# A change to a kernel

A Trainium2 kernel in Tile. Each change is traced through the code before it is run; then its result is given, and at the end why.

## The inputs

From the reference program:

~~~python
kernel_name = 'mk_gnn_preln_d1_gnn_r8_e49cb8'
_drawn_inputs = setup_inputs
def setup_inputs(seed: int=0):
    np.random.seed(seed)
    _w = jnp.asarray
    def _rec_inputs():
        import jax
        import jax.numpy as jnp
        _gk = jax.random.key(seed)
        x = -0.0003713 + 1 * jax.random.normal(jax.random.fold_in(_gk, 1), (6250, 256), jnp.float32)
        src = jax.random.randint(jax.random.fold_in(_gk, 2), (100000,), 0, 6250, jnp.int32)
        dst = jax.random.randint(jax.random.fold_in(_gk, 3), (100000,), 0, 6250, jnp.int32)
        _o = jnp.argsort(dst, stable=True)
        src = src[_o]
        dst = dst[_o]
        return (x, src, dst)
    x, src, dst = _rec_inputs()
    def _L0_gnn_setup():
        import jax, jax.numpy as jnp
        import numpy as np
        N = 6250
        E = 100000
        C = 256
        NOUT = 64
        NL = 4
        def _glorot(key, shape):
            fan_in, fan_out = (shape[-2], shape[-1])
            lim = np.sqrt(6.0 / (fan_in + fan_out)).astype(np.float32)
            return jax.random.uniform(key, shape, jnp.float32, -lim, lim)
        key = jax.random.key(seed)
        ks = jax.random.split(key, 16)
        inp = {'x': jax.random.normal(ks[0], (N, C), jnp.float32), 'src': jax.random.randint(ks[1], (E,), 0, N, jnp.int32), 'dst': jax.random.randint(ks[2], (E,), 0, N, jnp.int32), 'W1s': _glorot(ks[3], (NL - 1, C, C)), 'b1s': jax.random.normal(ks[4], (NL - 1, C), jnp.float32) * 0.01, 'W2s': _glorot(ks[5], (NL - 1, C, C)), 'b2s': jax.random.normal(ks[6], (NL - 1, C), jnp.float32) * 0.01, 'W3s': _glorot(ks[7], (NL - 1, C, C)), 'b3s': jax.random.normal(ks[8], (NL - 1, C), jnp.float32) * 0.01, 'cW1': _glorot(ks[9], (C, C)), 'cb1': jax.random.normal(ks[10], (C,), jnp.float32) * 0.01, 'cW2': _glorot(ks[11], (C, NOUT)), 'cb2': jax.random.normal(ks[12], (NOUT,), jnp.float32) * 0.01, 'cW3': _glorot(ks[13], (NOUT, C)), 'cb3': jax.random.normal(ks[14], (C,), jnp.float32) * 0.01}
        return inp
    _L0_gnn_all = _L0_gnn_setup()
    _L0_gnn_in = {k: v for k, v in _L0_gnn_all.items() if k in ('W1s', 'b1s', 'W2s', 'b2s', 'W3s', 'b3s', 'cW1', 'cb1', 'cW2', 'cb2', 'cW3', 'cb3')}
    del _L0_gnn_all
    return {'x': x, 'src': src, 'dst': dst, 'L0_gnn_W1s': _L0_gnn_in['W1s'], 'L0_gnn_b1s': _L0_gnn_in['b1s'], 'L0_gnn_W2s': _L0_gnn_in['W2s'], 'L0_gnn_b2s': _L0_gnn_in['b2s'], 'L0_gnn_W3s': _L0_gnn_in['W3s'], 'L0_gnn_b3s': _L0_gnn_in['b3s'], 'L0_gnn_cW1': _L0_gnn_in['cW1'], 'L0_gnn_cb1': _L0_gnn_in['cb1'], 'L0_gnn_cW2': _L0_gnn_in['cW2'], 'L0_gnn_cb2': _L0_gnn_in['cb2'], 'L0_gnn_cW3': _L0_gnn_in['cW3'], 'L0_gnn_cb3': _L0_gnn_in['cb3']}
def setup_inputs(seed=0):
    import zlib
    import numpy as np
    out = dict(_drawn_inputs(seed))
    spreads = {}
    factors = {'x': 36.531,
     'L0_gnn_b1s': 64.0,
     'L0_gnn_b2s': 39.015,
     'L0_gnn_b3s': 29.823,
     'L0_gnn_cb1': 200.0,
     'L0_gnn_cb2': 200.0,
     'L0_gnn_cb3': 200.0}
    for name, (base, spread) in spreads.items():
        noise = np.random.default_rng([zlib.crc32(name.encode()), seed]).standard_normal(out[name].shape)
        drawn = base * np.exp(spread * noise) if base else spread * noise
        out[name] = jnp.asarray(drawn.astype(out[name].dtype))
    for name, factor in factors.items():
        out[name] = (out[name] * factor).astype(out[name].dtype)
    return out
~~~

## The kernel

This version passes the check below. Parts that the changes do not touch are left out, as marked.

~~~python
import math
from contextlib import ExitStack
import concourse.bass as bass
import concourse.tile as tile
from concourse import mybir
from concourse.masks import make_identity
from concourse._compat import with_exitstack
F32 = mybir.dt.float32
I32 = mybir.dt.int32
U8 = mybir.dt.uint8
F32R = mybir.dt.float32r
BF16 = mybir.dt.bfloat16
AF = mybir.ActivationFunctionType
OP = mybir.AluOpType
PSUM = bass.MemoryType.PSUM
DRAM = bass.MemoryType.DRAM
P = 128
# ... lines 18 to 47 left out
):
    nc = tc.nc
    N, C = x.shape
    (E,) = src.shape
    NLAYER = W1s.shape[0]
    NOUT = cW2.shape[1]
    EPS = 1e-5
    KC = C // P
    NT = -(-N // P)
    LAST = N - (NT - 1) * P
    EC = -(-E // P)
    NB = NT + 1
# ... lines 60 to 65 left out
    const = ctx.enter_context(tc.tile_pool(name="const", bufs=1))
    dram = ctx.enter_context(tc.tile_pool(name="dram", bufs=1, space=DRAM))
# ... lines 68 to 70 left out
    nc.gpsimd.iota(iota_lo, pattern=[[1, P]], base=0, channel_multiplier=0,
                   allow_small_or_imprecise_dtypes=True)
# ... lines 73 to 80 left out
    slots = dram.tile([P * NSLOT, 1], I32, name="slots")
# ... lines 82 to 120 left out
    with tc.tile_pool(name="prep", bufs=1) as prep, tc.tile_pool(
        name="norm", bufs=2
    ) as norm, tc.tile_pool(
        name="prep_ps", bufs=2, space=PSUM
    ) as pps, tc.tile_pool(name="prep_ps1", bufs=1, space=PSUM) as pps1:
# ... lines 126 to 146 left out
        hi = prep.tile([P, EC], F32, name="hi")
# ... lines 148 to 158 left out
        nc.gpsimd.iota(before_i, pattern=[[1, P]], base=0, channel_multiplier=-1)
        before = prep.tile([P, P], F32, name="before")
        nc.vector.tensor_scalar(before, before_i, 0.0, None, op0=OP.is_gt)
        iota_t = prep.tile([P, NSLOT], F32, name="iota_t")
        nc.gpsimd.iota(iota_t, pattern=[[1, NSLOT]], base=0, channel_multiplier=0,
                       allow_small_or_imprecise_dtypes=True)
# ... lines 165 to 174 left out
        tiles = prep.tile([P, NB], F32, name="tiles")
# ... lines 176 to 178 left out
        base = prep.tile([P, NB], F32, name="base")
# ... lines 180 to 182 left out
        nc.tensor.matmul(prior, before, cnt, start=True, stop=True)
# ... lines 184 to 197 left out
        for s in range(0, NSLOT, 512):
            w = min(512, NSLOT - s)
            row = pps1.tile([1, 512], F32, name="row")
# ... lines 201 to 205 left out
        for b in range(NB):
            run = pps.tile([P, EC], F32, name="run")
# ... lines 208 to 210 left out
        slot = prep.tile([P, EC], I32, name="slot")
# ... lines 212 to 214 left out
        nc.vector.tensor_scalar(slot, slot, 7, None, op0=OP.arith_shift_right)
        addr = prep.tile([P, EC], I32, name="addr")
        nc.vector.scalar_tensor_tensor(addr, lane, float(NSLOT), slot, op0=OP.mult, op1=OP.add)
        scatters = []
        for c in range(EC):
            st = nc.gpsimd.indirect_dma_start(
                out=slots[:, :],
                out_offset=bass.IndirectOffsetOnAxis(ap=addr[:, c:c + 1], axis=0),
# ... lines 223 to 229 left out
        held = prep.tile([P, NSLOT], I32, name="held")
# ... lines 231 to 237 left out
        nc.vector.tensor_scalar(idx, held, 7, None, op0=OP.arith_shift_right)
# ... lines 239 to 270 left out
    work = ctx.enter_context(tc.tile_pool(name="work", bufs=2))
    gath = ctx.enter_context(tc.tile_pool(name="gath", bufs=24))
    hots = ctx.enter_context(tc.tile_pool(name="hots", bufs=AHEAD + 4))
    ps_e = ctx.enter_context(tc.tile_pool(name="ps_e", bufs=3, space=PSUM))
    ps_m = ctx.enter_context(tc.tile_pool(name="ps_m", bufs=5, space=PSUM))
    def aggregate(table):
        rows, hot, at = {}, {}, {}
        def ready(j):
            rows[j] = gath.tile([P, C], F32, name="rows")
# ... lines 280 to 285 left out
        with tc.manual_schedule(engines={mybir.EngineType.DVE}):
            for j in range(AHEAD):
                ready(j)
            for j in range(NTILE):
                if j % GR == 0:
                    _, at = nc.values_load_multi_w_load_instructions(
# ... lines 292 to 305 left out
            ps = ps_m.tile([P, GN * P], F32, name="ps")
# ... lines 307 to 317 left out
                ps = ps_m.tile([P, GN * P], F32, name="ps")
# ... lines 319 to 331 left out
                ps = ps_m.tile([P, 2, C], F32, name="ps")
# ... lines 333 to 383 left out
):
    nc = tc.nc
    N, C = x.shape
    (E,) = src.shape
    NLAYER = W1s.shape[0]
    NOUT = cW2.shape[1]
    EPS = 1e-5
    KC = C // P
    NT = -(-N // P)
    LAST = N - (NT - 1) * P
    GD = 4
    NSUB = 2 * NT
    GSUB = 64 // GD
    HW = NT * GD
    STEP = 64
    assert NT <= STEP and STEP * GD <= 256
    W = 512
    AHEAD = 3
    BATCH = 4
    EB = -(-E // P)
    NEAR = 11 * P
    EC = 892
    FULL = 112
    SLOTS, KR, PAD = 32, 64, P
    assert NSUB < P and FULL * EC < E <= FULL * EC + EC + 1
    NS = 24
    U = NT - NS
    caps = reach(E, N, NS)
# ... lines 412 to 415 left out
    wide = [(b, 4) for b in range(0, 24, 4)] + [(24, 3), (27, 3)]
    final = [(b, 4) for b in range(4, 32, 4)] + [(0, 4)]
    panels = [early] + [wide] * (NLAYER - 1) + [final]
    BUILT, FIRST = len(seq), early[0][1]
    nodes_of = [[(15, 4), (11, 4), (7, 4), (4, 3), (1, 3), (0, 1)]] * NLAYER + [
        [(13, 4), (9, 4), (5, 4), (1, 4), (0, 1)]]
    KS = [sum(n for _, n in g) for g in nodes_of]
# ... lines 423 to 429 stand in the diff
    assert max(caps[:max(KS)]) < SLOTS and max(caps[:NS - 1]) < SLOTS
    starts_of, wide_of, end_of = {}, {}, 0
    for b0, n in nodes_of[0]:
        for b in range(b0, b0 + n):
            starts_of[b], wide_of[b] = end_of, caps[b0 + n - 1]
            end_of += wide_of[b]
    def column(slot):
        kind, b = seq[slot]
        return b - NS if kind == "u" else U + NS - 1 - b
    const = ctx.enter_context(tc.tile_pool(name="const", bufs=1))
    dram = ctx.enter_context(tc.tile_pool(name="dram", bufs=1, space=DRAM))
    ps_g = ctx.enter_context(tc.tile_pool(name="ps_g", bufs=1, space=PSUM))
    ps_m = ctx.enter_context(tc.tile_pool(name="ps_m", bufs=2, space=PSUM))
    XY = const.tile([P, NT, 2 * C], F32R, name="XY")
# ... lines 444 to 450 stand in the diff
    goal = const.tile([P, 2, NS], BF16, name="goal")
    V = 6
    what = const.tile([P, NS, V], BF16, name="what")
    ids = const.tile([P, NS], I32, name="ids")
    extra = const.tile([P, 2, BATCH], BF16, name="extra")
    limit = const.tile([P, NS], F32, name="limit")
    mark = const.tile([1, 4], F32, name="mark")
    cT, loT = clT[:, 0], clT[:, 1]
    colf = const.tile([P, P], F32, name="colf")
    cols = const.tile([P, HW], BF16, name="cols")
    lanes = const.tile([P, P], BF16, name="lanes")
    eps = const.tile([P, 1], F32, name="eps")
# ... lines 463 to 468 stand in the diff
    def rows_io(ap, t0, n, sb, load):
        whole = n if t0 + n < NT or LAST == P else n - 1
        got = []
        if whole:
            d = ap[t0 * P:(t0 + whole) * P, :].rearrange("(t p) c -> p t c", p=P)
            s = sb[:, :whole, :]
            got.append(nc.sync.dma_start(out=s if load else d, in_=d if load else s))
        if whole < n:
            for r0, r1 in ((0, LAST // 16 * 16), (LAST // 16 * 16, LAST)):
                d = ap[(t0 + whole) * P + r0:(t0 + whole) * P + r1, :]
                s = sb[r0:r1, whole, :]
                got.append(nc.sync.dma_start(out=s if load else d, in_=d if load else s))
# ... lines 481 to 489 left out
    def wrote(key, ins, scattered=False):
        for name, alone in written.setdefault(key, []):
            if scattered or alone:
                tc.declare_no_dep(ins.ins, name, reason="each row is written once")
        written[key].append((ins.ins.name, scattered))
    placing = [False]
    def place_rows(key, ap, b, sb):
# ... lines 497 to 499 left out
        got = nc.gpsimd.indirect_dma_start(
            out=ap, out_offset=bass.IndirectOffsetOnAxis(ap=ids[:, b:b + 1], axis=0),
# ... lines 502 to 508 left out
    def load_biases(pool):
        R = 3 * NLAYER + 2
        rows = pool.tile([R, C], F32, name="brows", bufs=1)
# ... lines 512 to 519 left out
        bias = const.tile([P, KC, R], F32, name="bias")
        def turn():
            ps = ps_m.tile([P, W], F32, name="ps")
# ... lines 523 to 527 left out
        return turn, ([bias[:, :, l] for l in range(n)],
                      [bias[:, :, n + l] for l in range(NLAYER)] + [bias[:, :, R - 1]],
                      [bias[:, :, n + NLAYER + l] for l in range(NLAYER)])
    def fused(pool, w3_aps, w1_aps):
        loaded = []
        def load(l):
            if l < NLAYER:
                loaded.append((load_w("w3", w3_aps[l], pool, nc.scalar, bufs=2),
# ... lines 536 to 538 left out
        yield
        for l in range(NLAYER):
            w3, w1 = loaded[l]
            w3t = pool.tile([P, KC, C], F32, name="w3t", bufs=1)
            for k in range(KC):
                ps = ps_m.tile([P, W], F32, name="ps")
# ... lines 545 to 547 left out
                nc.scalar.copy(w3t[:, k, :], ps[:, :C])
            b3b = pool.tile([P, KC, P], F32, name="b3b", bufs=1)
            nc.gpsimd.tensor_copy(b3b, b3[l][:, :, None].to_broadcast([P, KC, P]))
            yield
            w = pool.tile([P, KC + 1, C], F32, name="w31", bufs=1)
            for i in range(KC + 1):
                ps = ps_m.tile([P, W], F32, name="ps")
# ... lines 555 to 558 left out
                nc.scalar.copy(w[:, i, :], ps[:, :C])
            nc.sync.dma_start(out=w31d[l], in_=w.rearrange("p k c -> p (k c)"))
            load(l + 2)
            yield
    paced, asks = [], []
    def after(ins, reason, what=None):
        what = paced if what is None else what
        if what:
            tc.add_manual_dep(
                ins.ins, what[0],
                mybir.DependencyInfo(mybir.DependencyClass.Sync,
                                     mybir.DependencyReason.DATA),
                reason=reason,
# ... lines 572 to 580 stand in the diff
    def look(pool):
        firsts_i = pool.tile([1, EB], I32, name="near_i", bufs=1)
        with nc.allow_non_contiguous_dma(reason="each tile's first destination"):
            nc.sync.dma_start(out=firsts_i, in_=bass.AP(tensor=dst.tensor, offset=dst.offset,
                                                        ap=[[0, 1], [P, EB]]))
# ... lines 586 to 600 stand in the diff
        ones = pool.tile([P, P], F32, name="ones", bufs=1)
        nc.vector.memset(ones, 1.0)
        edge = pool.tile([P, GSUB + 1], F32, name="edge", bufs=1)
        nc.gpsimd.iota(edge, pattern=[[-GD, GSUB + 1]], base=0, channel_multiplier=0,
                       allow_small_or_imprecise_dtypes=True)
# ... lines 606 to 611 stand in the diff
            e0, e1 = h * (EB // 2), EB // 2 if h == 0 else EB
            ps = ps_m.tile([P, W], F32, name="ps")
            nc.tensor.matmul(ps[:NSUB, :e1 - e0], ones[0:1, :NSUB], firsts[:, e0:e1],
                             start=True, stop=True)
            nc.vector.tensor_scalar(junk[:NSUB, e0:e1], ps[:NSUB, :e1 - e0], low[:NSUB, 0:1], None,
                                    op0=OP.is_lt, op1=OP.add, accum_out=half[:NSUB, h:h + 1])
        nc.scalar.dma_start(out=padded[0:E].rearrange("(o e) -> o e", o=16),
                            in_=src.rearrange("(o e) -> o e", o=16))
        nc.scalar.dma_start(out=padded[E:E + KR].rearrange("(o e) -> o e", o=1),
                            in_=src[E - KR:E].rearrange("(o e) -> o e", o=1))
        at = pool.tile([P, 1], F32, name="at_f", bufs=1)
        nc.vector.tensor_tensor(at[:NSUB], half[:NSUB, 0:1], half[:NSUB, 1:2], OP.add)
        nc.vector.tensor_scalar(at[:NSUB], at[:NSUB], -1.0, float(P), op0=OP.add, op1=OP.mult)
        nc.vector.tensor_scalar(at[:NSUB], at[:NSUB], 0.0, float(E - NEAR), op0=OP.max, op1=OP.min)
        at_i = pool.tile([P, 1], I32, name="at_i", bufs=1)
        nc.vector.tensor_copy(at_i[:NSUB], at[:NSUB])
        near_i = pool.tile([P, NEAR], I32, name="near_i", bufs=1)
        nc.gpsimd.indirect_dma_start(
            out=near_i[:NSUB, :], out_offset=None, in_=dst.rearrange("(o e) -> o e", o=1),
            in_offset=bass.IndirectOffsetOnAxis(ap=at_i[:NSUB, 0:1], axis=1),
        )
        yield
        nc.gpsimd.iota(place, pattern=[[0, 1]], base=0, channel_multiplier=1,
                       allow_small_or_imprecise_dtypes=True)
        for b in range(NS):
            nc.gpsimd.memset(limit[:, b:b + 1], float(caps[b] if b < max(KS) else SLOTS - 1))
        node = pool.tile([P, GSUB], F32, name="node", bufs=1)
        nc.gpsimd.iota(node, pattern=[[STEP * GD, GSUB]], base=0, channel_multiplier=STEP * 64,
                       allow_small_or_imprecise_dtypes=True)
        yield
        near = pool.tile([P, NEAR], F32, name="near", bufs=1)
        nc.vector.tensor_scalar(near[:NSUB], near_i[:NSUB], low[:NSUB, 0:1], None, op0=OP.subtract)
# ... lines 644 to 657 stand in the diff
        nc.vector.tensor_scalar(first[:NSUB], less[:NSUB], at[:NSUB, 0:1], None, op0=OP.add)
# ... lines 659 to 669 stand in the diff
        nc.tensor.matmul(ps[:, :NS], whole[:NSUB, :], ident[:NSUB, 0:2 * NS:2],
                         start=True, stop=True)
        nc.scalar.copy(begins, ps[:, :NS])
        yield
# ... lines 674 to 691 stand in the diff
                    ps = ps_m.tile([P, W], F32, name="ps")
                    for k in range(4):
                        nc.tensor.transpose(ps[:, k * NSUB:(k + 1) * NSUB], t[:NSUB, i + k, :],
                                            ident[:NSUB, :NSUB])
# ... lines 696 to 702 stand in the diff
        down = pool.tile([P, EC], F32, name="near", bufs=1)
        nc.vector.tensor_tensor(down, run[:, 1:EC + 1], run[:, :EC], OP.is_lt)
        nc.vector.tensor_reduce(wrong[:, 0:1], down, axis=mybir.AxisListType.X, op=OP.max)
        size = pool.tile([P, GSUB], F32, name="size", bufs=1)
        nc.vector.tensor_tensor(size[:NSUB], less[:NSUB, 1:], less[:NSUB, :GSUB], OP.subtract)
        nc.vector.tensor_scalar(size[:NSUB], size[:NSUB], float(P), None, op0=OP.is_gt)
        nc.vector.tensor_reduce(wrong[:NSUB, 1:2], size[:NSUB], axis=mybir.AxisListType.X,
                                op=OP.max)
        nc.vector.tensor_scalar(wrong[:NSUB, 2:3], less[:NSUB, GSUB:], float(NEAR), None,
                                op0=OP.is_ge)
        nc.vector.scalar_tensor_tensor(wrong[:NSUB, 2:3], first[:NSUB, GSUB:], float(E),
                                       wrong[:NSUB, 2:3], op0=OP.is_lt, op1=OP.mult)
        bad = ps_m.tile([P, W], F32, name="ps")
        nc.tensor.matmul(bad[:1, :4], ones[:, 0:1], wrong, start=True, stop=True)
        total = pool.tile([1, 1], F32, name="total", bufs=1)
        nc.vector.tensor_reduce(total, bad[:1, :4], axis=mybir.AxisListType.X, op=OP.add)
        nc.vector.tensor_scalar(good, total, 0.0, None, op0=OP.is_equal)
        yield
    def ranking(pool):
        consts = pool.tile([P, 2, P], BF16, name="near_i", bufs=1)
        one_b, upon = consts[:, 0], consts[:, 1]
        nc.gpsimd.memset(one_b, 1.0)
        nc.gpsimd.tensor_scalar(upon, colf, place[:, 0:1], -1.0, op0=OP.is_gt, op1=OP.add)
        nc.gpsimd.tensor_copy(what[:, :, 0], place[:, 0:1].to_broadcast([P, NS]))
        nc.gpsimd.tensor_copy(what[:, :, 1], colf[:, :NS])
# ... lines 728 to 746 stand in the diff
        nc.scalar.copy(what[:, :, 2], ps[:, :NS])
        yield
        D2 = DEG // 2
        deg = pool.tile([P, NS], F32, name="deg", bufs=1)
        nc.gpsimd.tensor_scalar(deg, small, float(DEG - 1), None, op0=OP.min)
        hots = []
        for d in range(2):
            hot = pool.tile([P, D2, NS], BF16, name=("f", "hi")[d], bufs=1)
            nc.gpsimd.tensor_tensor(hot, deg[:, None, :].to_broadcast([P, D2, NS]),
                                    colf[:, d * D2:(d + 1) * D2, None].to_broadcast([P, D2, NS]),
                                    OP.subtract)
            nc.gpsimd.tensor_scalar(hot, hot, 0.0, None, op0=OP.is_equal)
            hots.append(hot)
        ps = ps_m.tile([P, W], F32, name="ps")
        nc.tensor.matmul(ps[:, :NS], upon, small, start=True, stop=False)
        nc.tensor.matmul(ps[:, :NS], one_b, small, start=False, stop=True)
        at = pool.tile([P, NS], I32, name="at_i", bufs=1)
        nc.vector.tensor_tensor(at, ps[:, :NS], begins, OP.add)
        yield
# ... lines 766 to 768 left out
        def counts(d):
            for left in (one_b, upon):
                ps = ps_m.tile([P, W], F32, name="ps")
                nc.tensor.matmul(ps[:, :D2 * NS], left, hots[d].rearrange("p d g -> p (d g)"),
                                 start=True, stop=True)
                pss.append(ps)
        counts(0)
        yield
        for d in range(2):
            run = pool.tile([P, D2, NS], F32, name=("rel", "near")[d], bufs=1)
            runs.append(run)
            flat = run.rearrange("p d g -> p (d g)")
            nc.vector.tensor_tensor_scan(flat, one_f[:, 0:1].to_broadcast([P, D2 * NS]),
                                         pss[2 * d][:, :D2 * NS], 0.0 if d == 0 else last[:, 0:1],
                                         op0=OP.mult, op1=OP.add)
# ... lines 784 to 786 left out
            nc.gpsimd.tensor_tensor(run, run, hots[d], OP.mult)
# ... lines 788 to 805 left out
    def normed(pool, ps_t, ps_z):
# ... lines 807 to 819 left out
        def moments(s):
# ... lines 821 to 825 left out
            if (i0 + n) % G == 0 or i0 + n == NT:
# ... lines 827 to 829 left out
                nc.scalar.activation(std[:, :m], mv[:, t0:t0 + m, 1], AF.Sqrt, bias=eps)
                stds.append((s, t0, m, std))
        def settle(s):
            while stds and stds[0][0] <= s:
                _, t0, m, std = stds.pop(0)
                nc.vector.reciprocal(rstd[:, t0:t0 + m], std[:, :m])
                nc.vector.scalar_tensor_tensor(shift[:, t0:t0 + m], mv[:, t0:t0 + m, 0], -1.0,
                                               rstd[:, t0:t0 + m], op0=OP.mult, op1=OP.mult)
        def scale(s):
            i0, n = pairs[s]
            h[s] = pool.tile([P, 2, C], F32, name="h", bufs=2)
            for i in range(i0, i0 + n):
                nc.scalar.activation(h[s][:, i - i0, :], xs[i // G * G][:, i % G, :], AF.Relu,
                                     bias=shift[:, i:i + 1], scale=rstd[:, i:i + 1])
        def turn(s):
            n = pairs[s][1]
            hs = h.pop(s)
            pt = ps_t.tile([P, W], F32, name="agg")
# ... lines 848 to 852 left out
            nc.scalar.copy(ht[s][:, :, :n * P],
                           pt.rearrange("p (c n) -> p c n", c=KC)[:, :, :n * P])
        def times(s):
            n = pairs[s][1]
            t = ht.pop(s)
            zp[s] = ps_z.tile([P, W], F32, name="bp")
# ... lines 859 to 863 left out
        def out(s):
            n = pairs[s][1]
            zs[s] = pool.tile([P, 2, C], F32, name="zs", bufs=4)
            nc.vector.tensor_copy(zs[s][:, :n, :],
                                  zp.pop(s)[:, :n * C].rearrange("p (i c) -> p i c", c=C))
        def high(s):
            i0, n = pairs[s]
# ... lines 871 to 877 stand in the diff
            i0, n = pairs[s]
            rows_io(tables[0], i0, n, zs.pop(s), False)
        for t0 in range(0, 4 * G, G):
            load(t0)
        yield
        for s in range(G):
            moments(s)
        settle(G)
        yield
        for s in range(len(pairs) + 5):
            if s % (G // 2) == 0 and s and s * 2 + 3 * G < NT:
                load(s * 2 + 3 * G)
            for lag, f in ((3, out), (4, high), (0, scale), (1, turn), (2, times), (-G, moments),
                           (4, low), (5, keep)):
                if 0 <= s - lag < len(pairs) and (f is not moments or s - lag >= G):
                    f(s - lag)
# ... lines 894 to 901 stand in the diff
        ) as ps_t, tc.tile_pool(name="ps_z", bufs=2, space=PSUM) as ps_z:
            looked = look(prep)
            ranked = ranking(prep)
            next(looked)
            rows = normed(prep, ps_t, ps_z)
            next(rows)
            make_identity(nc, ident)
# ... lines 909 to 911 left out
            ahead_w = fused(prep, [W3s[l] for l in range(NLAYER)],
                            [W1s[l + 1] for l in range(NLAYER - 1)] + [cW1])
            next(ahead_w)
            next(looked)
            for t, pattern, base in ((cols[:, :U * GD], [[1, U], [STEP, GD]], NS),
                                     (cols[:, U * GD:], [[1, NS], [STEP, GD]], 0),
                                     (lanes, [[1, P]], 0), (colf, [[1, P]], 0)):
                nc.gpsimd.iota(t, pattern=pattern, base=base, channel_multiplier=0,
                               allow_small_or_imprecise_dtypes=True)
# ... lines 921 to 931 stand in the diff
                if i in RANK:
                    next(ranked)
            assert next(ranked, 0) == 0 and next(looked, 0) == 0
        work = ctx.enter_context(tc.tile_pool(name="work", bufs=1))
        mat = {}
        weights = {}
        def load_weights(l):
            w2 = load_w("w2", W2s[l] if l < NLAYER else cW2, work, nc.sync)
            if l < NLAYER:
                w3 = work.tile([P, KC + 1, C], F32, name="w3")
                nc.sync.dma_start(out=w3.rearrange("p k c -> p (k c)"), in_=w31d[l])
            else:
# ... lines 944 to 946 left out
                row = late.tile([P, C], F32, name="cb3r", bufs=1)
                nc.sync.dma_start(out=row, in_=bass.AP(tensor=cb3.tensor, offset=cb3.offset,
                                                       ap=[[0, P], [1, C]]))
                w3 = (w3, row)
            weights[l] = w2, w3
        batches = []
        for slot in range(BUILT):
            c = column(slot)
            batches += [(slot, 2 * c + half, half, q0) for half in range(2)
                        for q0 in range(0, GSUB, BATCH)]
            if slot == TOP:
                batches.append((slot, None, 1, GSUB - BATCH))
        hot = {}
        pairs = {}
        def pair(hots, k):
            if k < len(batches):
                slot, s, half, q0 = batches[k]
# ... lines 964 to 967 left out
                elif q0 == 0:
                    pairs[slot, half] = hots.tile([P, 2, GSUB, 2], BF16, name="pairs", bufs=3)
                    nc.scalar.copy(pairs[slot, half],
                                   clT[:, :, :, s, None].to_broadcast([P, 2, GSUB, 2]))
        def codes(k, t):
            slot, s, half, q0 = batches[k]
# ... lines 974 to 985 left out
        def high_hot(hots, k):
            if k < len(batches):
                hi = hots.tile([P, BATCH, HW], BF16, name="hi", bufs=2)
# ... lines 989 to 991 left out
        def build(hots, ats, ps_b):
# ... lines 993 to 996 left out
            step, held = 0, None
            for k, (slot, s, half, q0) in enumerate(batches):
                if half == 0 and q0 == 0:
                    at = own_at[0] = ats.tile([P, NT, P], U8, name="at", bufs=2)
# ... lines 1001 to 1040 left out
        CH = 7
        def fetch(l, p):
            b0, n = panels[l][p]
            c = len(mat.setdefault((l, p), [])) * P
            at = chunks.tile([P, 4, CH * P], U8, name="at", bufs=5)
# ... lines 1046 to 1058 left out
        def step(visit):
# ... lines 1060 to 1070 left out
        def tick(layer):
            now[0] += 1
            run = [f for t, f in due if t <= now[0]]
# ... lines 1074 to 1096 left out
        def bring():
            while wanted and lent[0] < BACK:
# ... lines 1099 to 1104 left out
                if j < NS:
                    waits(got[0], spread[l], "rows are placed one by one")
                else:
                    for g in got:
                        for name in spread.get(l, ()):
                            tc.declare_no_dep(g.ins, name, reason="other rows are read")
                        waits(g, lies[l, j], "these rows were stored before")
# ... lines 1112 to 1133 left out
        def mlp(l, blocks, h1, hurry, far):
# ... lines 1135 to 1145 left out
            def second(i):
                if i == 0:
                    h2.append(work.tile([P, KC, W], F32, name="h2"))
                ps = ps_m.tile([P, W], F32, name="ps")
# ... lines 1150 to 1153 left out
                later(soon, lambda: nc.scalar.activation(h2[0][:, i, :w], ps[:, :w], AF.Relu,
                                                         bias=b2[l][:, i:i + 1]))
            front = -(-n // 2)
            def head_second():
                h2.append(work.tile([P, KC, W], F32, name="h2"))
                ps = ps_m.tile([P, W], F32, name="ps")
# ... lines 1160 to 1166 left out
                def act():
                    for p1, c0, c1 in ((P, 0, n - front), (NOUT, n - front, front)):
                        if c1 > c0:
                            nc.scalar.activation(h2[0][:p1, 0, c0 * P:c1 * P],
                                                 ps[:p1, c0 * P:c1 * P], AF.Relu,
                                                 bias=b2[l][:p1, 0:1])
# ... lines 1173 to 1191 left out
            def head_third():
                w3, row = weights[l][1]
                sets = [(o, f, m) for o, f, m in ((0, 0, front), (NOUT, front, n - front)) if m]
                pss = []
                for k, (o, f, m) in enumerate(sets):
# ... lines 1197 to 1200 left out
                    pss.append(ps_m.tile([P, W], F32, name="ps"))
# ... lines 1202 to 1229 left out
            def third(i):
                m = min(2, n - i)
                w3 = weights[l][1]
                ps = ps_m.tile([P, W], F32, name="ps")
# ... lines 1234 to 1244 left out
                def store():
                    for i0, k, kind, b in runs_of(i, m):
                        rows = z[:, i0 - i:i0 - i + k, :]
# ... lines 1248 to 1288 left out
            queue.append(dict(steps=[seconds, thirds], first=now[0] + wait,
                              last=now[0] + wait + (0 if hurry else SPAN),
                              far=2 if hurry else far, hurry=hurry))
        class ByNode:
# ... lines 1293 to 1317 left out
            def send(self, upto):
                if self.l == 0:
                    upto = min(upto, self.upto[self.listed - 1])
                while self.sent < min(upto, len(self.order)):
# ... lines 1322 to 1324 left out
                        t = gath.tile([P, 2, C], F32, name="rows")
# ... lines 1326 to 1328 left out
                    if c < caps[b]:
                        o = starts_of[b] + c
                        at = idxN[:, o:o + 1]
                    else:
                        at = ids[:, b:b + 1]
# ... lines 1334 to 1337 left out
                    if self.sent == 0 and self.l:
                        waits(got, [name for name, _ in written[f"table{self.l}"]], "rows are placed one by one")
# ... lines 1340 to 1358 left out
            def pair(self, g, c, r):
                rows = self.rows.pop((g, c))
# ... lines 1361 to 1384 left out
            def finish(self, b, n, g, u):
                def turn():
# ... lines 1387 to 1393 left out
                    if i == 1 or g == n - 1:
# ... lines 1395 to 1397 left out
                        for c in range(KC):
                            nc.scalar.activation(h1[:, c, (g - i) * P:(g + 1) * P],
                                                 self.pt[:, c, :(i + 1) * P], AF.Relu,
                                                 bias=b1[self.l][:, c:c + 1])
# ... lines 1402 to 1409 left out
        def listed(pool, ps_b):
# ... lines 1411 to 1439 left out
            at = pool.tile([P, NS], I32, name="at")
# ... lines 1441 to 1449 left out
            run = pool.tile([P, end_of], I32, name="lane", bufs=2)
# ... lines 1451 to 1461 left out
                some = pool.tile(shape, F32, name="some", bufs=1)
# ... lines 1463 to 1487 left out
            one_f = pool.tile([P, 1], F32, name="one_f")
# ... lines 1489 to 1497 left out
            run = pool.tile([P, len(high) + 1, SLOTS], I32, name="lane", bufs=2)
# ... lines 1499 to 1508 left out
            for b in high:
# ... lines 1510 to 1512 left out
                hi = pool.tile([P, 2 * SLOTS], I32, name="block", bufs=2)
                nc.vector.tensor_scalar(hi[:, :m], edges, 7, None, op0=OP.arith_shift_right)
                both = pool.tile([P, 3, 2 * SLOTS], F32, name="moved", bufs=2)
# ... lines 1516 to 1599 left out
        def product(l, p, ps_a, beside):
# ... lines 1601 to 1631 left out
            for c in range(KC):
# ... lines 1633 to 1635 left out
                else:
                    nc.scalar.activation(h1[:, c, :w], agg[c][:, :w], AF.Relu,
                                         bias=b1[l][:, c:c + 1])
# ... lines 1639 to 1653 left out
        chunks = ctx.enter_context(tc.tile_pool(name="chunks", bufs=1))
        with tc.tile_pool(name="hots", bufs=1) as hots, tc.tile_pool(
            name="ats", bufs=1
        ) as ats, tc.tile_pool(name="rings", bufs=AHEAD + 2) as rings, tc.tile_pool(
            name="gath", bufs=9
        ) as gath, tc.tile_pool(name="nd", bufs=1) as nd, tc.tile_pool(
            name="ps_a", bufs=2, space=PSUM
        ) as ps_a, tc.tile_pool(name="ps_b", bufs=2, space=PSUM) as ps_b:
# ... lines 1662 to 1664 left out
            while now[0] < PRE:
# ... lines 1666 to 1671 left out
                if built[0] == GSUB * (FIRST - 1) + 6:
                    at = chunks.tile([P, 4, CH * P], U8, name="at", bufs=5)
# ... lines 1674 to 1683 left out
        late = ctx.enter_context(tc.tile_pool(name="late", bufs=1))
        rings = ctx.enter_context(tc.tile_pool(name="rings2", bufs=AHEAD + 6))
        gath = ctx.enter_context(tc.tile_pool(name="gath2", bufs=11))
# ... lines 1687 to 1693 left out
    given_out.extend(name for name, _ in written["out"])
# ... lines 1695 to 1728 left out
def kernel(**inputs):
# ... lines 1730 to 1734 left out
    for name in _INS:
        a = _np.ascontiguousarray(inputs[name])
        arrays[f"in_{name}_dram"] = a
        args.append(nc.dram_tensor(f"in_{name}_dram", a.shape, mybir.dt.from_np(a.dtype), kind="ExternalInput").ap())
    shape, dtype = _OUT
    args.append(nc.dram_tensor("out_0_dram", shape, mybir.dt.from_np(_np.dtype(dtype)), kind="ExternalOutput").ap())
# ... lines 1741 to 1744 left out
~~~

## The check

Each version is built for the chip and then run in the instruction-level simulator with its race detector on. The run must end, and the outputs must be finite and agree with the reference within bounds. A version can fail by a data race, a semaphore race, a deadlock, NaN or inf, wrong values, a read of memory that it has not written, or a refusal by the build. The simulator fills memory that was never written with NaN and refuses most reads of bytes that still belong to an earlier tile. Tile gives a tile its slot at its first write; tiles of one tag take their slots in the order in which the code first writes them, while other ready work may be reordered; a deadlock over slots is found when the kernel is built.

## Change 1, to the kernel above

~~~diff
--- before.py
+++ after.py
@@ -423,7 +423,7 @@
     for l in range(NLAYER + 1):
         assert sorted(seq[b + i] for b, n in panels[l] for i in range(n)) == sorted(
             [("u", b) for b in range(NS, NT)] + [("s", b) for b in range(KS[l], NS)])
-    DEG, EASY = 40, 17
+    DEG, EASY = 40, (7, 15)
     TOP = seq.index(("s", NS - 1))
     LONG = P - 4 * BATCH
     HIGH = BATCH * GD
@@ -444,7 +444,7 @@
     ident = const.tile([P, P], F32, name="ident")
     ident_r = const.tile([P, P], F32R, name="ident_r")
     clT = const.tile([P, 2, GSUB, 2 * BUILT], BF16, name="clT")
-    cN = const.tile([P, GSUB, 2 * NS], BF16, name="cN")
+    cN = const.tile([P, 2 * NS, GSUB], BF16, name="cN")
     begins = const.tile([P, NS], F32, name="begins")
     place = const.tile([P, 1], F32, name="place")
     idxN = const.tile([P, end_of], I32, name="idxN")
@@ -463,6 +463,7 @@
     tables = [dram.tile([N + PAD, C], F32, name=f"table{l}") for l in range(NLAYER + 1)]
     owns = [dram.tile([P * max(KS), C], F32, name=f"own{l}") for l in range(NLAYER + 1)]
     padded = dram.tile([E + KR], I32, name="padded")
+    joined = dram.tile([E], I32, name="joined")
     w31d = [dram.tile([P, (KC + 1) * C], F32, name=f"w31_{l}") for l in range(NLAYER)]
     mats = [dram.tile([P, n, NT * P], U8, name=f"mat{p}")
             for p, n in enumerate([4] * (BUILT // 4) + [BUILT % 4] * (BUILT % 4 > 0))]
@@ -572,9 +573,9 @@
             )
     def ask(n):
         for _ in range(min(n, len(asks))):
-            to, e, at = asks.pop(0)
+            to, at = asks.pop(0)
             got = nc.gpsimd.indirect_dma_start(
-                out=to, out_offset=None, in_=e.rearrange("(o e) -> o e", o=1),
+                out=to, out_offset=None, in_=joined.rearrange("(o e) -> o e", o=1),
                 in_offset=bass.IndirectOffsetOnAxis(ap=at, axis=1),
             )
             after(got, "edges are asked for a few at a time")
@@ -586,15 +587,18 @@
         FAR = 1 << 20
         run = pool.tile([P, EC + 1], I32, name="run", bufs=1)
         nc.gpsimd.memset(run, FAR)
+        both = pool.tile([P, EC], I32, name="both", bufs=1)
+        nc.gpsimd.memset(both, 0)
+        for e, t, m in ((dst, run, EC + 1), (src, both, EC)):
+            nc.sync.dma_start(out=t[:FULL, :], in_=bass.AP(tensor=e.tensor, offset=e.offset,
+                                                           ap=[[EC, FULL], [1, m]]))
+            nc.sync.dma_start(out=t[FULL:FULL + 1, :E - FULL * EC],
+                              in_=e[FULL * EC:E].rearrange("(o e) -> o e", o=1))
         zero = pool.tile([P, C], F32, name="f", bufs=1)
         nc.gpsimd.memset(zero, 0.0)
         for t in tables:
             nc.scalar.dma_start(out=t[N:N + PAD, :], in_=zero)
         yield
-        nc.sync.dma_start(out=run[:FULL, :], in_=bass.AP(tensor=dst.tensor, offset=dst.offset,
-                                                         ap=[[EC, FULL], [1, EC + 1]]))
-        nc.sync.dma_start(out=run[FULL:FULL + 1, :E - FULL * EC],
-                          in_=dst[FULL * EC:E].rearrange("(o e) -> o e", o=1))
         low = pool.tile([P, 1], F32, name="low", bufs=1)
         nc.gpsimd.iota(low, pattern=[[0, 1]], base=0, channel_multiplier=64,
                        allow_small_or_imprecise_dtypes=True)
@@ -606,6 +610,12 @@
         nc.gpsimd.tensor_scalar(edge, edge, 0.5, None, op0=OP.add)
         firsts = pool.tile([1, EB], F32, name="near", bufs=1)
         nc.vector.tensor_copy(firsts, firsts_i)
+        nc.vector.scalar_tensor_tensor(both, run[:, :EC], 13, both, op0=OP.logical_shift_left,
+                                       op1=OP.bitwise_or)
+        nc.scalar.dma_start(out=joined[0:FULL * EC].rearrange("(p c) -> p c", c=EC),
+                            in_=both[:FULL, :])
+        nc.scalar.dma_start(out=joined[FULL * EC:E].rearrange("(o e) -> o e", o=1),
+                            in_=both[FULL:FULL + 1, :E - FULL * EC])
         half = pool.tile([P, 2], F32, name="half", bufs=1)
         junk = pool.tile([P, NEAR], BF16, name="ws", bufs=1)
         for h in range(2):
@@ -644,14 +654,14 @@
         less = pool.tile([P, GSUB + 1], F32, name="less", bufs=1)
         junk2 = near_i.bitcast(BF16)[:, :NEAR]
         DV = 11
-        for q in range(GSUB + 1):
-            if q < DV:
+        for k in range(GSUB + 1 - DV):
+            for q in range(2 * k, min(2 * k + 2, DV)):
                 nc.vector.tensor_scalar(junk[:NSUB], near[:NSUB], float(GD * q), None,
                                         op0=OP.is_lt, op1=OP.add, accum_out=less[:NSUB, q:q + 1])
-            else:
-                nc.scalar.activation(junk2[:NSUB], near[:NSUB], AF.Sign, bias=edge[:NSUB, q:q + 1],
-                                     accum_out=less[:NSUB, q:q + 1])
-                yield
+            q = DV + k
+            nc.scalar.activation(junk2[:NSUB], near[:NSUB], AF.Sign, bias=edge[:NSUB, q:q + 1],
+                                 accum_out=less[:NSUB, q:q + 1])
+            yield
         nc.vector.tensor_scalar(less[:NSUB, DV:], less[:NSUB, DV:], -0.5, float(NEAR // 2),
                                 op0=OP.mult, op1=OP.add)
         first = pool.tile([P, GSUB + 1], F32, name="first", bufs=1)
@@ -659,11 +669,9 @@
         starts = pool.tile([NSUB, GSUB], I32, name="starts", bufs=1)
         nc.vector.tensor_scalar(starts, first[:NSUB, :GSUB], float(E - P), None, op0=OP.min)
         wd = pool.tile([P, GSUB, P], I32, name="wd", bufs=1)
-        ws = pool.tile([P, GSUB, P], I32, name="ws", bufs=1)
         for q in range(GSUB):
-            for w, e in ((wd, dst), (ws, src)):
-                asks.append((w[:NSUB, q, :], e, starts[:, q:q + 1]))
-        ask(2 * GSUB // 4)
+            asks.append((wd[:NSUB, q, :], starts[:, q:q + 1]))
+        ask(GSUB // 4)
         ps = ps_m.tile([P, W], F32, name="ps")
         whole = pool.tile([P, P], F32, name="f", bufs=1)
         nc.vector.tensor_copy(whole[:NSUB], first[:NSUB, 0:1].to_broadcast([NSUB, P]))
@@ -674,18 +682,16 @@
         H = GSUB // 4
         for q0 in range(0, GSUB, H):
             cut = slice(q0, q0 + H)
-            ask(len(asks) - 2 * (GSUB - q0 - H))
+            ask(len(asks) - (GSUB - q0 - H))
             r = pool.tile([P, H, P], F32, name="rel", bufs=1)
             f = pool.tile([P, H, P], F32, name="f", bufs=1)
             hi = pool.tile([P, H, P], I32, name="hi", bufs=1)
-            nc.vector.tensor_scalar(hi[:NSUB], ws[:NSUB, cut, :], 7, None,
+            nc.vector.tensor_scalar(hi[:NSUB], wd[:NSUB, cut, :], 7, None,
                                     op0=OP.arith_shift_right)
-            nc.vector.scalar_tensor_tensor(r[:NSUB], wd[:NSUB, cut, :], float(STEP), hi[:NSUB],
-                                           op0=OP.mult, op1=OP.add)
-            nc.vector.tensor_tensor(r[:NSUB], r[:NSUB],
+            nc.vector.tensor_tensor(r[:NSUB], hi[:NSUB],
                                     node[:NSUB, cut, None].to_broadcast([NSUB, H, P]), OP.subtract)
-            nc.vector.scalar_tensor_tensor(f[:NSUB], hi[:NSUB], float(-P), ws[:NSUB, cut, :],
-                                           op0=OP.mult, op1=OP.add)
+            nc.vector.tensor_scalar(hi[:NSUB], wd[:NSUB, cut, :], P - 1, None, op0=OP.bitwise_and)
+            nc.scalar.copy(f[:NSUB], hi[:NSUB])
             yield
             for t, o in ((r, cT), (f, loT)):
                 for i in range(0, H, 4):
@@ -696,7 +702,8 @@
                     v = ps[:, :4 * NSUB].rearrange("p (q s) -> p q s", q=4)
                     nc.scalar.copy(o[:, q0 + i:q0 + i + 4, :2 * U], v[:, :, 2 * NS:])
                     if t is r:
-                        nc.scalar.copy(cN[:, q0 + i:q0 + i + 4, :], v[:, :, :2 * NS])
+                        nc.scalar.copy(cN[:, :, q0 + i:q0 + i + 4],
+                                       v[:, :, :2 * NS].rearrange("p q s -> p s q"))
             yield
         wrong = pool.tile([P, 4], F32, name="wrong", bufs=1)
         nc.vector.memset(wrong, 0.0)
@@ -728,19 +735,44 @@
         one_f = pool.tile([P, 1], F32, name="low", bufs=1)
         nc.gpsimd.memset(one_f, 1.0)
         yield
-        step = pool.tile([P, GD + 1, GSUB, 2 * NS], BF16, name="wd", bufs=1)
-        mine = pool.tile([P, 2 * NS, GSUB, GD], BF16, name="ws", bufs=1)
+        lag = pool.tile([P, P], F32, name="lag", bufs=1)
+        nc.gpsimd.iota(lag, pattern=[[1, P]], base=0, channel_multiplier=-GD,
+                       allow_small_or_imprecise_dtypes=True)
+        SUB = P // GD
+        row = pool.tile([P, 2], F32, name="row", bufs=1)
+        nc.vector.memset(row[:, 0:1], 0.0)
+        for t in range(1, GD):
+            nc.vector.tensor_scalar(row[:, 1:2], place, float(SUB * t), float(P - 1), op0=OP.is_ge,
+                                    op1=OP.mult)
+            nc.vector.tensor_tensor(row[:, 0:1], row[:, 0:1], row[:, 1:2], OP.add)
+        nc.vector.tensor_scalar(row[:, 1:2], row[:, 0:1], 0.0, None, op0=OP.is_gt)
+        less_t = pool.tile([P, 2, P], BF16, name="less_t", bufs=1)
+        nc.vector.tensor_scalar(less_t[:SUB, 1], lag[:SUB], float(GD - 1), -1.0, op0=OP.is_equal,
+                                op1=OP.mult)
+        nc.vector.tensor_scalar(lag, lag, row[:, 0:1], None, op0=OP.add)
+        this = pool.tile([P, P], F32, name="this", bufs=1)
+        nc.vector.tensor_scalar(this, lag, 0.0, None, op0=OP.is_equal)
+        nc.vector.tensor_scalar(lag, lag, -1.0, row[:, 1:2], op0=OP.is_equal, op1=OP.mult)
+        nc.vector.tensor_tensor(less_t[:, 0], this, lag, OP.subtract)
+        yield
+        step = pool.tile([P, GD + 1, 2 * NS, GSUB], BF16, name="wd", bufs=1)
         for t in range(GD + 1):
             nc.vector.tensor_scalar(step[:, t], cN, float(STEP * t), None, op0=OP.is_ge)
-        for t in range(GD):
-            nc.vector.tensor_tensor(mine[:, :, :, t].rearrange("p s q -> p q s"), step[:, t],
-                                    step[:, t + 1], OP.subtract)
         yield
         ps = ps_m.tile([P, W], F32, name="ps")
-        for g in range(NS):
-            nc.tensor.matmul(ps[:, g:g + 1],
-                             mine[:, 2 * g:2 * g + 2].rearrange("p h q t -> p (h q t)"),
-                             one_b[:, 0:1], start=True, stop=True)
+        for t in range(GD + 1):
+            for g in range(NS):
+                o, c = (SUB * t, g) if t < GD else (0, NS + g)
+                nc.tensor.matmul(ps[o:o + SUB, c:c + 1],
+                                 step[:, t, 2 * g:2 * g + 2].rearrange("p h q -> p (h q)"),
+                                 one_b[:, 0:1], start=True, stop=True)
+        yield
+        upto = pool.tile([P, 2, NS], BF16, name="upto", bufs=1)
+        nc.scalar.copy(upto[:, 0], ps[:, :NS])
+        nc.scalar.copy(upto[:SUB, 1], ps[:SUB, NS:2 * NS])
+        ps = ps_m.tile([P, W], F32, name="ps")
+        nc.tensor.matmul(ps[:, :NS], less_t[:, 0], upto[:, 0], start=True, stop=False)
+        nc.tensor.matmul(ps[:, :NS], less_t[:SUB, 1], upto[:SUB, 1], start=False, stop=True)
         yield
         small = pool.tile([P, NS], BF16, name="small", bufs=1)
         nc.scalar.copy(small, ps[:, :NS])
@@ -871,7 +903,7 @@
             nc.scalar.copy(XY[:, i0:i0 + n, :C], zs[s][:, :n, :])
         def low(s):
             i0, n = pairs[s]
-            engine = nc.vector if s < EASY else nc.gpsimd
+            engine = nc.vector if EASY[0] <= s < EASY[1] else nc.gpsimd
             engine.tensor_tensor(XY[:, i0:i0 + n, C:], zs[s][:, :n, :],
                                     XY[:, i0:i0 + n, :C].bitcast(F32), OP.subtract)
         def keep(s):
@@ -894,8 +926,8 @@
             settle(s + G - 1)
             yield
     sums = ps_g.tile([P, W], F32, name="sums")
-    LOOK = (3, 5, 7, 9, 11, 13, 14, 16, 18)
-    RANK = (2, 18, 20, 21, 22, 24, 25, 27, 28)
+    LOOK = (9, 10, 11, 12, 13, 14, 15, 16, 17)
+    RANK = (18, 19, 20, 22, 23, 25, 26, 28, 29)
     with tc.manual_schedule():
         with tc.tile_pool(name="prep", bufs=2) as prep, tc.tile_pool(
             name="ps_t", bufs=2, space=PSUM
@@ -921,11 +953,14 @@
             next(looked)
             next(rows)
             turn_biases()
+            next(ranked)
+            next(ranked)
             for _ in range(2 * NLAYER):
                 next(looked)
                 next(ahead_w)
+                next(rows)
             next(looked)
-            for i, _ in enumerate(rows):
+            for i, _ in enumerate(rows, 2 * NLAYER):
                 ask(2)
                 if i in LOOK:
                     next(looked)
~~~

### Trace

1. Hunks in order.
   - `EASY` becomes a pair, and `low(s)` picks its engine from it.
   - `cN` is turned to [P, 2*NS, GSUB] with the same bytes.
   - A DRAM tile `joined` [E] is added, and `asks` now holds pairs gathered from `joined`.
   - The `run` loads move before the first yield of `look`. A `both` tile (tag "both") is added, combined by shift/or and stored to `joined`.
   - The `less` loop is regrouped.
   - `ws` as an int tile is dropped, and `hi`, `r`, `f` come from `wd` alone.
   - In `ranking`, `mine` is dropped. `lag`, `row`, `less_t`, `this`, `upto` are added, with matmuls into 32-partition slices of one `ps`.
   - `LOOK` and `RANK` are renumbered. Two `next(ranked)` come before the `2 * NLAYER` loop, and that loop also does `next(rows)`.

2. Packing. `run[:, :EC]` shifted left by 13, or'ed with `both`. src is at most 6249, below 8192, so the fields do not overlap; dst at most 6249 gives a word below 2^26. Row 111 of `dst` reads 111*892 + 893 = 99905 elements, within E. The last row has 100000 - 99904 = 96 elements. `FAR` shifted overflows, but only `both[FULL:FULL + 1, :96]` and the full rows are stored, so no overflowed value reaches `joined`.

3. Unpacking. `wd >> 7` is dst*64 + (src >> 7), which is the old `wd*STEP + hi`. `wd & 127` is src & 127, the old `f`. Are the operations exact above 2^24? The Trainium skill's page on DVE scalar operands and raw-bit mode says AND/OR and logical shifts act on the raw 32-bit lane. It does not name the arithmetic right shift there, so that part stays lightly open. The subtract of `node` works on values near 400000, exact in fp32.

4. `joined` before its readers. Both stores are written in `look` section 2; the first `ask(GSUB // 4)` is in section 10. It is a Tile DRAM tile written and read under its own name, so Tile tracks the dependency.

5. Yields of `look`.
   - Y1 follows the zero stores, Y2 the `near_i` gather, Y3 `node`.
   - The `less` loop has `GSUB + 1 - DV` = 6 trips, giving Y4..Y9.
   - Y10 follows `begins`, Y11..Y18 are the four `q0` trips, and Y19 follows `good`.
   - NLAYER is 3. The driver takes one next, then one, then one (after the iotas), then 6, then 1, then 9 in `LOOK`: 19. The closing assert on `looked` holds.

6. The `less` loop itself: k=0 does q=0,1 on the vector engine and q=11 on the scalar; k=2 does 4,5 and 13; k=5 does only q=10 and q=16. All 17 columns are written.

7. Yields of `ranking`. Section 1 ends after `one_f`; section 2 is the new `lag`/`row`/`less_t` block. Previously `RANK` began at loop trip 2, after Y10. Now both sections are emitted after Y3 and before Y4. Which tiles do these sections take? The unchanged lines say:
   - `consts = pool.tile([P, 2, P], BF16, name="near_i", bufs=1)`
   - `one_f = pool.tile([P, 1], F32, name="low", bufs=1)`

   Both tags have one slot and belong to live tiles of `look`.

8. Liveness at that point.
   - `near_i` [P, NEAR] was first written by the indirect gather before Y2. It is still to be read by `nc.vector.tensor_scalar(near[:NSUB], near_i[:NSUB], low[:NSUB, 0:1], ...)`, the first instruction after Y3. Its bytes are then used as `junk2 = near_i.bitcast(BF16)[:, :NEAR]` by six scalar activations through Y9.
   - `low` is still to be read by that same `near` instruction.

   So in code order `nc.gpsimd.memset(one_b, 1.0)` comes before every one of those accesses, yet it needs the slot they hold.

9. Can the waiting still resolve? The memset of `one_b` on gpsimd waits for the release of `near_i`, hence for `near` on the vector engine and the six activations. On gpsimd behind the memset stand `upon`, the `what` copies, `one_f`, and then section 2's `nc.gpsimd.iota(lag, ...)`.
   - On the vector engine, section 2 emits the `row` operations on `place` (ready, written before Y3).
   - It then emits `nc.vector.tensor_scalar(less_t[:SUB, 1], lag[:SUB], ...)`, which reads `lag`. The vector instruction `near` is emitted after it.

   The whole region sits under `with tc.manual_schedule():`, whose name and bare form put each engine in the written order; its body is not printed. In that order: gpsimd memset → waits vector `near` → stands behind vector `less_t` → waits gpsimd `lag` → stands behind the gpsimd memset. The cycle is closed.

10. Would another slot break it? `bufs=1` is given on each of those tiles explicitly, so the pool's `bufs=2` does not apply. `low` makes a second cycle of the same kind: `one_f` needs the slot that `near` still reads. Only a scheduler that moved `near` ahead of `less_t` on the vector engine would escape.

11. Remaining places.
    - Space: the "ws" tag falls from 8192 to 2816 bytes among the printed users, saving 5376. Additions are 3568 + 512 + 8 + 512 + 512 + 96 bytes, about 5248 with padding to 32, so the total does not grow.
    - `step` under "wd" is 5*48*16*2 = 7680, below 8192.
    - The matmul slices `ps[o:o + SUB, c:c + 1]` start at 0, 32, 64, 96 with 32 columns of weights, legal column tiles. The t=4 group uses columns 24..47 of quadrant 0. Each is a closed single matmul, so another `start` clears bits but no data.
    - `lag` algebra: for partition 32t'+j, column m, `this` needs m = 4j + t', using 127*t' + m - 4p = m - 4j - t'. The minus-one diagonal with m = 4j + t' - 1 subtracts the next threshold. `less_t[:SUB, 1]` covers m = 4j + 3. Counts come out as differences of the steps.
    - `RANK` has 9 entries plus 2, which matches the two added yields.

12. Weighing. The arithmetic, space and counts hold. The arithmetic shift on words above 2^24 is a possible, minor doubt. The early `next(ranked)` pair puts first writes of one-slot tags "near_i" and "low" ahead of the last uses of their former tiles, with a vector instruction that ties the two engines in a ring. That is met when the kernel is built, before any value is computed. The forecast is a deadlock over slots.

Verdict before the run: it deadlocks (chance of passing: 6 in 100).

### Result

The version deadlocked.

~~~text
DeadlockException: Deadlock detected!
Tile near_i_284 (needed by I-285, InstMemset from kernel.py::731) is waiting for a slot of tag 'near_i' (without tag= or offset=, a tile's tag is its name) of pool 'prep' (bufs=1); all of that tag's slots are held by near_i_201.
If the tiles on a line above must be live at the same time, raise bufs= for their tag or give some of them another tag.
  line 1776, in kernel: with tile.TileContext(nc) as tc:
~~~

## Trying a fix

Step 9 of the trace found this ring. The message's near_i_284, needed by the memset I-285, is the `consts` tile of `ranking`; the holder near_i_201 is the gathered tile of `look`, still to be read by `near` and written through `junk2`. Here both early sections are put behind those accesses.

~~~diff
--- before.py
+++ after.py
@@ -954,6 +954,4 @@
             next(rows)
             turn_biases()
-            next(ranked)
-            next(ranked)
             for _ in range(2 * NLAYER):
                 next(looked)
@@ -961,4 +959,6 @@
                 next(rows)
             next(looked)
+            next(ranked)
+            next(ranked)
             for i, _ in enumerate(rows, 2 * NLAYER):
                 ask(2)
~~~

After the tenth yield of `look`, `near` and all six activations on `junk2` stand ahead of the memset of `one_b`, and the last read of `low` stands ahead of `one_f`, so both slots can be released. Section 2 takes only tags of its own. The counts stay 19 for `looked` and 11 for `ranked`, and no tile grows. What remains is a fault that the deadlock hid, such as the integer shift. Chance of passing: 85 in 100.

The patched version passed the check.

The run confirms that both sections, emitted after the tenth yield of `look`, leave no ring, and that the rest of the change passes; the patched version was not run on a chip. The patch cures the fault. It gives up the early placement of the two `next(ranked)` calls. The message's other remedy, another tag, would have to cover `low` as well as `near_i` to keep that placement; no printed run tried it.

## Why change 1 failed

The deciding rule is in the message: with `bufs=1`, a tile's first write waits until the tile that holds the slot is released, so every access to the holder, read or write, must be able to finish without that write.

Before the change, `RANK` began at trip 2 of the loop over `rows`, after the tenth yield of `look`. By then every access to `look`'s `near_i` and `low` was already written.

On a chip. The build stops while the instructions are being ordered, so no program exists and nothing reaches a chip.

The trace in hindsight. Steps 7 to 9 decided it: the yield count places both `ranking` sections between yields 3 and 4 of `look`, and the ring follows.

Step 10 is false in "Only a scheduler that moved `near` ahead of `less_t`". Moving `lag`'s iota ahead of the gpsimd memsets would also open both rings, since it needs neither `one_b` nor `one_f`. Neither move alone need let the build finish, though. `nc.gpsimd.tensor_copy(b3b, ...)` of `fused` is written on gpsimd behind the memset of `one_b`. If the lines left out there read `b3b` for a matmul, as is likely, `nc.scalar.copy(w[:, i, :], ps[:, :C])` waits for it, and the later Sign activations, which the memset waits for, stand behind that copy.

Step 9 rested on the meaning of `tc.manual_schedule()`, which is not printed; the message fits it. The `low` ring of step 10 is not named by the message and was not run alone; the patched version has neither ring.

The shift doubt of step 3 is settled for the simulator, since the patched version keeps those lines.

To carry over. When a change runs a generator's sections earlier among another's, list each one-slot tag those sections write first, and check that the former tile's last access, read or write, is already emitted, or that no chain of written order and waits, on one engine or across several, puts that access behind the new tile's first write.
